# A change to a kernel

A Trainium2 kernel in raw Bass. Each change is traced through the code before it is run; then its result is given, and at the end why.

## The inputs

From the reference program:

~~~python
kernel_name = 'mk_lm_tower_d2_tok_ids512_r4_ae2697'
~~~

The reference program's inputs, by name, type and shape:

~~~text
x: int32 [1, 2048]
L0_tok_w: float32 [50257, 128]
L0_attn_w_qkv: float32 [128, 384]
L0_attn_w_proj: float32 [128, 128]
L0_ffn_gate_w: float32 [64, 128]
L0_ffn_w1: float32 [64, 128, 128]
L0_ffn_w3: float32 [64, 128, 128]
L0_ffn_w2: float32 [64, 128, 128]
L0_ffn_sw1: float32 [128, 352]
L0_ffn_sw3: float32 [128, 352]
L0_ffn_sw2: float32 [352, 128]
L1_attn_pe: float32 [2, 512, 128]
L1_attn_conv_w: float32 [128, 128, 3]
L1_attn_conv_b: float32 [128]
L1_attn_in_proj_w: float32 [384, 128]
L1_attn_in_proj_b: float32 [384]
L1_attn_out_proj_w: float32 [128, 128]
L1_attn_out_proj_b: float32 [128]
L1_attn_ln1_g: float32 [128]
L1_attn_ln1_b: float32 [128]
L1_attn_w1: float32 [256, 128]
L1_attn_b1: float32 [256]
L1_attn_w2: float32 [128, 256]
L1_attn_b2: float32 [128]
L1_attn_ln2_g: float32 [128]
L1_attn_ln2_b: float32 [128]
L1_ffn_router_w: float32 [128, 4]
L1_ffn_router_b: float32 [4]
L1_ffn_enc_w1: float32 [4, 128, 256]
L1_ffn_enc_b1: float32 [4, 256]
L1_ffn_enc_w2: float32 [4, 256, 256]
L1_ffn_enc_b2: float32 [4, 256]
L1_ffn_enc_g: float32 [4, 256]
L1_ffn_enc_beta: float32 [4, 256]
L1_ffn_attn_in_w: float32 [4, 256, 768]
L1_ffn_attn_in_b: float32 [4, 768]
L1_ffn_attn_out_w: float32 [4, 256, 256]
L1_ffn_attn_out_b: float32 [4, 256]
L1_ffn_lstm_wi_f: float32 [4, 256, 1024]
L1_ffn_lstm_wh_f: float32 [4, 256, 1024]
L1_ffn_lstm_b_f: float32 [4, 1024]
L1_ffn_lstm_wi_b: float32 [4, 256, 1024]
L1_ffn_lstm_wh_b: float32 [4, 256, 1024]
L1_ffn_lstm_b_b: float32 [4, 1024]
L1_ffn_sig_w1: float32 [4, 512, 256]
L1_ffn_sig_b1: float32 [4, 256]
L1_ffn_sig_w2: float32 [4, 256, 256]
L1_ffn_sig_b2: float32 [4, 256]
L1_ffn_tan_w1: float32 [4, 512, 256]
L1_ffn_tan_b1: float32 [4, 256]
L1_ffn_tan_w2: float32 [4, 256, 256]
L1_ffn_tan_b2: float32 [4, 256]
L1_ffn_dec_w1: float32 [4, 256, 256]
L1_ffn_dec_b1: float32 [4, 256]
L1_ffn_dec_w2: float32 [4, 256, 128]
L1_ffn_dec_b2: float32 [4, 128]
L1_ffn_dec_g: float32 [4, 128]
L1_ffn_dec_beta: float32 [4, 128]
~~~

## The kernel

This version passes the check below. Parts that the changes do not touch are left out, as marked.

~~~python
import numpy as np
from contextlib import ExitStack
import concourse.bass as bass
from concourse import mybir
# ... lines 5 to 10 stand in the diff
P = 128
T = 2048
D = 128
TILES = T // P
BLK = 512
BLKS = T // BLK
EPS = 1e-5
NEG = -1e30
HEADS = 8
HD = D // HEADS
class Core:
    def __init__(self, nc, ctx):
        self.nc = nc
        self.loaded = nc.alloc_semaphore("loaded")
        self.loaded_odd = nc.alloc_semaphore("loaded_odd")
        self.stored = nc.alloc_semaphore("stored")
        self.multiplied = nc.alloc_semaphore("multiplied")
        self.evacuated = nc.alloc_semaphore("evacuated")
        self.activated = nc.alloc_semaphore("activated")
        self.stepped = nc.alloc_semaphore("stepped")
        self.vectored = nc.alloc_semaphore("vectored")
        self.transposed = nc.alloc_semaphore("transposed")
        self.copied = nc.alloc_semaphore("copied")
        self.pooled = nc.alloc_semaphore("pooled")
        self.gathered = nc.alloc_semaphore("gathered")
        self.first, self.last = self.loaded.num, self.pooled.num
        self.count = 0
        self.psum = ctx.enter_context(nc.psum_tensor("banks", [P, 8, BLK], F32))
        self.ident = ctx.enter_context(nc.sbuf_tensor("ident", [P, P], F32))
# ... lines 40 to 42 left out
    def sb(self, mem, name, shape, dtype=F32):
        self.count += 1
        return mem.enter_context(self.nc.sbuf_tensor(f"{name}_{self.count}", shape, dtype))
    def clear(self):
        with self.nc.Block() as block:
            @block.vector
            def _(dve):
                dve.sem_clear(range(self.first, self.last + 1))
class Chain:
    def __init__(self, eng, sem):
        self.eng, self.sem, self.n = eng, sem, 0
    def __call__(self, ins):
        self.n += 1
        ins.then_inc(self.sem, 1)
        self.eng.wait_ge(self.sem, self.n)
def constants(c):
    nc = c.nc
    with nc.Block() as block:
        @block.gpsimd
        def _(pool):
            step = Chain(pool, c.pooled)
            step(nc.gpsimd.memset(c.ident[:, :], 0.0))
            step(nc.gpsimd.affine_select(out=c.ident[:, :], in_=c.ident[:, :], compare_op=ALU.not_equal,
                                         fill=1.0, base=0, pattern=[[-1, P]], channel_multiplier=1))
            step(nc.gpsimd.memset(c.identb[:, :], 0.0))
            step(nc.gpsimd.affine_select(out=c.identb[:, :], in_=c.identb[:, :], compare_op=ALU.not_equal,
                                         fill=1.0, base=0, pattern=[[-1, P]], channel_multiplier=1))
            step(nc.gpsimd.memset(c.headmask[:, :], 1.0))
            step(nc.gpsimd.affine_select(out=c.headmask[:, :], in_=c.headmask[:, :], compare_op=ALU.is_ge,
                                         fill=0.0, base=0, pattern=[[-HD, HEADS]], channel_multiplier=1))
            step(nc.gpsimd.affine_select(out=c.headmask[:, :], in_=c.headmask[:, :], compare_op=ALU.is_ge,
                                         fill=0.0, base=HD - 1, pattern=[[HD, HEADS]], channel_multiplier=-1))
# ... lines 75 to 79 left out
        def _(pool):
            nc.gpsimd.dma_start(idx[:, :], ids).then_inc(c.gathered, 16)
            pool.wait_ge(c.gathered, 16)
            for i in range(TILES):
                nc.gpsimd.indirect_dma_start(
                    out=c.x[:, i, :], out_offset=None, in_=table,
                    in_offset=bass.IndirectOffsetOnAxis(ap=idx[:, i:i + 1], axis=0),
                ).then_inc(c.gathered, 16)
            pool.wait_ge(c.gathered, 16 * (TILES + 1))
def normalize(c, src, dst, n, width, gamma=None, beta=None, loads=(), plus=None, residual=None):
    nc = c.nc
    with ExitStack() as mem:
# ... lines 92 to 95 left out
        block = mem.enter_context(nc.Block())
# ... lines 97 to 101 left out
        def _(sp):
            for to, frm in loads:
                sp.dma_start(to, frm).then_inc(c.loaded, 16)
            if loads:
                sp.wait_ge(c.loaded, 16 * len(loads))
        @block.vector
        def _(dve):
# ... lines 109 to 118 left out
            nc.vector.tensor_scalar(var[:, :], var[:, :], 1.0 / width, EPS, ALU.mult, ALU.add).then_inc(c.vectored, 1)
# ... lines 120 to 128 left out
        def _(act):
            act.wait_ge(c.vectored, 1)
            nc.scalar.activation(std[:, :], var[:, :], ACT.Sqrt).then_inc(c.activated, 1)
    c.clear()
def transpose_tiles(c, tiles):
    nc = c.nc
    with nc.Block() as block:
        @block.tensor
        def _(pe):
            for j, (sources, _) in enumerate(tiles):
                if j >= 8:
                    pe.wait_ge(c.evacuated, j - 7)
                for q, source in enumerate(sources):
                    last = nc.tensor.transpose(c.psum[:, j % 8, q * P:(q + 1) * P], source, c.ident[:, :])
                last.then_inc(c.transposed, 1)
        @block.scalar
        def _(act):
            for j, (sources, target) in enumerate(tiles):
                act.wait_ge(c.transposed, j + 1)
                nc.scalar.activation(target, c.psum[:, j % 8, :len(sources) * P], ACT.Copy).then_inc(c.evacuated, 1)
    c.clear()
def dense_features(c, xT, w, kt, mt, out, func, bias=None, loads=(), m_size=P):
    nc = c.nc
    jobs = [(m, b) for m in range(mt) for b in range(BLKS)]
    with nc.Block() as block:
        @block.sync
        def _(sp):
            for to, frm in loads:
                sp.dma_start(to, frm).then_inc(c.loaded, 16)
        @block.tensor
        def _(pe):
            if loads:
                pe.wait_ge(c.loaded, 16 * len(loads))
            for j, (m, b) in enumerate(jobs):
                if j >= 8:
                    pe.wait_ge(c.evacuated, j - 7)
                for k in range(kt):
                    last = nc.tensor.matmul(c.psum[0:m_size, j % 8, :], w(k, m), xT(k, b),
# ... lines 167 to 180 left out
def dense_tokens(c, xT, w, kt, cols, out, plus=None, loads=(), scale=None):
    nc = c.nc
    jobs = [(i, n) for i in range(TILES) for n in range(len(cols))]
    with nc.Block() as block:
        @block.sync
        def _(sp):
            for to, frm in loads:
                sp.dma_start(to, frm).then_inc(c.loaded, 16)
        @block.tensor
        def _(pe):
            if loads:
                pe.wait_ge(c.loaded, 16 * len(loads))
            for j, (i, n) in enumerate(jobs):
                if j >= 8:
                    pe.wait_ge(c.evacuated, j - 7)
                for k in range(kt):
                    last = nc.tensor.matmul(c.psum[:, j % 8, 0:cols[n]], xT(k, i), w(k, n),
# ... lines 198 to 227 left out
            def _(pool):
                step = Chain(pool, c.pooled)
                step(nc.gpsimd.memset(mask[:, :], 0.0))
                step(nc.gpsimd.affine_select(out=mask[:, :], in_=mask[:, :], compare_op=ALU.is_ge, fill=NEG,
                                             base=0, pattern=[[1, span * P]], channel_multiplier=-1))
                step(nc.gpsimd.affine_select(out=mask[:, :], in_=mask[:, :], compare_op=ALU.is_ge, fill=NEG,
                                             base=2 * w * P, pattern=[[-1, span * P]], channel_multiplier=1))
# ... lines 235 to 306 left out
        def sb(name, shape):
            return c.sb(mem, name, shape)
# ... lines 309 to 330 left out
        def _(dve):
            for h in range(HEADS):
                nc.vector.tensor_scalar(kTm[:, h, :], kT[:, :], c.headmask[:, h:h + 1], None, ALU.mult)
    c.clear()
EXPERTS0, TOPK, SHARED = 64, 8, 352
SHARED_PARTS = [(0, 128), (128, 128), (256, 96)]
def moe(c, gate_wT, w1, w3, w2, sw1, sw3, sw2):
    nc = c.nc
    with ExitStack() as mem:
        def sb(name, shape):
            return c.sb(mem, name, shape)
# ... lines 342 to 357 left out
        with nc.Block() as block:
            @block.vector
            def _(dve):
# ... lines 361 to 363 left out
                for i in range(TILES):
                    dve.wait_ge(c.vectored, i + 1)
                    last = nc.vector.match_replace(rest[:, i, :], best[:, i, :], logits[:, i, :], -3e38)
# ... lines 367 to 377 left out
            def _(act):
                act.wait_ge(c.stepped, 2)
                nc.scalar.activation(gate[:, :, :], gate[:, :, :], ACT.Exp).then_inc(c.activated, 1)
# ... lines 381 to 383 left out
def shared_expert(c, xT, s1, s3, s2):
    nc = c.nc
    parts = len(SHARED_PARTS)
# ... lines 387 to 392 left out
            def _(pe):
                for j, (m, b) in enumerate(jobs):
                    a, n = SHARED_PARTS[m]
                    if j >= 4:
                        pe.wait_ge(c.evacuated, j - 3)
                    nc.tensor.matmul(c.psum[0:n, 2 * (j % 4), :], s1[:, a:a + n], xT[:, b * BLK:(b + 1) * BLK],
                                     start=True, stop=True)
                    nc.tensor.matmul(c.psum[0:n, 2 * (j % 4) + 1, :], s3[:, a:a + n], xT[:, b * BLK:(b + 1) * BLK],
                                     start=True, stop=True).then_inc(c.multiplied, 1)
            @block.scalar
            def _(act):
                for j, (m, b) in enumerate(jobs):
                    n = SHARED_PARTS[m][1]
                    act.wait_ge(c.multiplied, j + 1)
                    if j >= 2:
                        act.wait_ge(c.evacuated, j - 1)
                    nc.scalar.activation(sig[0:n, j % 2, :], c.psum[0:n, 2 * (j % 4), :], ACT.Sigmoid).then_inc(c.activated, 1)
            @block.vector
            def _(dve):
                step = Chain(dve, c.stepped)
                for j, (m, b) in enumerate(jobs):
                    n = SHARED_PARTS[m][1]
                    h = hid[0:n, m, b * BLK:(b + 1) * BLK]
                    dve.wait_ge(c.activated, j + 1)
                    step(nc.vector.tensor_tensor(h, sig[0:n, j % 2, :], c.psum[0:n, 2 * (j % 4), :], ALU.mult))
                    nc.vector.tensor_tensor(h, h, c.psum[0:n, 2 * (j % 4) + 1, :], ALU.mult).then_inc(c.evacuated, 1)
# ... lines 419 to 422 left out
def routed_experts(c, xT, gate, w1, w3, w2):
# ... lines 424 to 426 left out
    with ExitStack() as mem:
# ... lines 428 to 434 left out
            def _(dve):
                dve.sem_inc(hidden, 2)
                dve.sem_inc(output, 6)
                dve.sem_inc(added, 4)
        with nc.Block() as block:
            @block.sync
            def _(sp):
                with sp.Fori(0, PAIRS) as pair:
                    for par in range(2):
                        sp.wait_ge(output, pair * 8 + (4 * par + 2))
                        for j, w in enumerate((w1, w3, w2)):
                            sp.dma_start(wt[:, par, j, :], w[bass.ds(pair * 2 + par, 1), :, :].rearrange("a p n -> p (a n)")
                                         ).then_inc(weights[par], 16)
            @block.tensor
            def _(pe):
# ... lines 450 to 458 left out
                def down(n0, pos):
# ... lines 460 to 462 left out
                    for t in range(4):
                        last = nc.tensor.matmul(c.psum[:, 4 + q, t * D:(t + 1) * D], hid[:, q, t * P:(t + 1) * P],
                                                wt[:, par, 2, :], start=True, stop=True)
                    last.then_inc(output, 1)
# ... lines 467 to 476 left out
            def _(act):
                with act.Fori(0, PAIRS) as pair:
                    for pos in range(8):
                        act.wait_ge(c.multiplied, pair * 8 + (pos + 1))
                        act.wait_ge(hidden, pair * 8 + (pos + 1))
                        nc.scalar.activation(sig[:, pos % 2, :], c.psum[:, 2 * (pos % 2), :], ACT.Sigmoid).then_inc(c.activated, 1)
            @block.vector
            def _(dve):
                def make_hidden(n0, pos):
                    q = pos % 2
                    dve.wait_ge(c.activated, n0 + pos + 1)
                    nc.vector.tensor_tensor(sig[:, q, :], sig[:, q, :], c.psum[:, 2 * q, :], ALU.mult).then_inc(c.stepped, 1)
                    dve.wait_ge(c.stepped, n0 + pos + 1)
                    dve.wait_ge(output, n0 + pos + 5)
                    nc.vector.tensor_tensor(hid[:, q, :], sig[:, q, :], c.psum[:, 2 * q + 1, :], ALU.mult).then_inc(hidden, 1)
                def add(n0, pos, e):
# ... lines 493 to 495 left out
                    for t in range(4):
                        i = 4 * b + t
                        last = nc.vector.scalar_tensor_tensor(
                            out=c.x[:, i, :], in0=c.psum[:, 4 + q, t * D:(t + 1) * D], scalar=gate[:, i, bass.ds(e, 1)],
                            in1=c.x[:, i, :], op0=ALU.mult, op1=ALU.add)
                    last.then_inc(added, 1)
# ... lines 502 to 511 left out
def layer1_attention(c, a):
    nc = c.nc
    with ExitStack() as mem:
        def sb(name, shape):
            return c.sb(mem, name, shape)
# ... lines 517 to 538 left out
            def _(dve):
                nc.vector.memset(xT[:, 0:1], 0.0)
                nc.vector.memset(xT[:, T + 1:T + 2], 0.0)
# ... lines 542 to 559 left out
        with nc.Block() as block:
            @block.vector
            def _(dve):
                nc.vector.tensor_tensor(h[:, :, :], h[:, :, :], out_b[:, :].unsqueeze(1).to_broadcast([P, TILES, D]), ALU.add)
# ... lines 564 to 567 left out
            dense_features(c, lambda k, b: cols(b), lambda k, m: w1[:, m * D:(m + 1) * D], 1, 2,
                           lambda m, b: hid[:, m, b * BLK:(b + 1) * BLK], ACT.Relu, bias=lambda m: b1[:, m:m + 1])
            dense_tokens(c, lambda k, i: hid[:, k, i * P:(i + 1) * P], lambda k, n: w2[:, k, :], 2, [D],
                         lambda i, n: h[:, i, :], plus=lambda i, n: b2[:, :])
        normalize(c, h[:, :, :], h[:, :, :], TILES, D, gamma=ln[:, 2, :], beta=ln[:, 3, :], plus=xn[:, :, :],
                  residual=c.x[:, :, :])
EXPERTS = 4
W = 256
KT = W // P
GROUPS = 4
GH = 4
PARTS = 6
STACK = PARTS * HD
# ... lines 581 to 586 stand in the diff
def expert_front(c, a, e, xT, zx):
    nc = c.nc
    with ExitStack() as mem:
        oT = c.sb(mem, "f_oT", [P, GROUPS, T])
        with ExitStack() as m1:
            qkv = c.sb(m1, "f_qkv", [P, TILES, 3 * W])
            with ExitStack() as m2:
                w1, b1 = c.sb(m2, "f_w1", [P, W]), c.sb(m2, "f_b1", [P, KT])
                w2, rows = c.sb(m2, "f_w2", [P, KT, W]), c.sb(m2, "f_rows", [P, 3, W])
                hid, h = c.sb(m2, "f_hid", [P, KT, T]), c.sb(m2, "f_h", [P, TILES, W])
                loads = [(w1[:, :], a["enc_w1"][e]), (b1[:, :], a["enc_b1"][e]), (w2[:, :, :], a["enc_w2"][e])]
                loads += [(rows[:, j, :], wide(a[n][e])) for j, n in enumerate(("enc_b2", "enc_g", "enc_beta"))]
                dense_features(c, lambda k, b: xT[:, b * BLK:(b + 1) * BLK], lambda k, m: w1[:, m * P:(m + 1) * P], 1, KT,
                               lambda m, b: hid[:, m, b * BLK:(b + 1) * BLK], ACT.Relu, bias=lambda m: b1[:, m:m + 1],
                               loads=loads)
                dense_tokens(c, lambda k, i: hid[:, k, i * P:(i + 1) * P], lambda k, n: w2[:, k, :], KT, [W],
                             lambda i, n: h[:, i, :], plus=lambda i, n: rows[:, 0, :])
                normalize(c, h[:, :, :], h[:, :, :], TILES, W, gamma=rows[:, 1, :], beta=rows[:, 2, :])
                transpose_tiles(c, [([h[:, 4 * b + q, k * P:(k + 1) * P] for q in range(4)], hid[:, k, b * BLK:(b + 1) * BLK])
                                    for k in range(KT) for b in range(BLKS)])
                with ExitStack() as m3:
                    win, bin_ = c.sb(m3, "f_in_w", [P, KT, 3 * W]), c.sb(m3, "f_in_b", [P, 3 * W])
                    at = [(0, BLK), (BLK, 3 * W)]
                    dense_tokens(c, lambda k, i: hid[:, k, i * P:(i + 1) * P], lambda k, n: win[:, k, at[n][0]:at[n][1]],
                                 KT, [y - x for x, y in at], lambda i, n: qkv[:, i, at[n][0]:at[n][1]],
                                 plus=lambda i, n: bin_[:, at[n][0]:at[n][1]],
# ... lines 613 to 615 left out
        wo, bo = c.sb(mem, "f_wo", [P, GROUPS, W]), c.sb(mem, "f_bo", [P, KT])
        with nc.Block() as block:
            @block.vector
            def _(dve):
                nc.vector.memset(wo[:, :, :], 0.0)
# ... lines 621 to 624 left out
        for d, way in enumerate("fb"):
            input_projection(c, hT, a["lstm_wi_" + way][e], a["lstm_b_" + way][e], zx[d], e)
def input_projection(c, hT, wi_dram, b_dram, zx, e):
    nc = c.nc
    with ExitStack() as mem:
        wi, bias = c.sb(mem, "p_wi", [P, KT, GATES]), c.sb(mem, "p_b", [P, GATES])
        stage = c.sb(mem, "p_stage", [P, 4, GATES])
        with nc.Block() as block:
            @block.sync
            def _(sp):
                sp.dma_start(wi[:, :, :], wi_dram).then_inc(c.loaded, 16)
                sp.dma_start(bias[:, :], wide(b_dram)).then_inc(c.loaded, 16)
                for i in range(TILES):
                    sp.wait_ge(c.evacuated, 2 * (i + 1))
                    sp.dma_start(zx[i * P:(i + 1) * P, :, bass.ds(e, 1), :].rearrange("t j c n -> t j (c n)"),
                                 stage[:, i % 4, :].rearrange("p (j n) -> p j n", j=4)).then_inc(c.stored, 16)
                    if i % 4 == 3:
                        sp.wait_ge(c.stored, 16 * (i + 1))
                        sp.sem_inc(c.pooled, 1)
            @block.tensor
            def _(pe):
                pe.wait_ge(c.loaded, 32)
                for j in range(2 * TILES):
# ... lines 648 to 650 left out
                    for k in range(KT):
                        last = nc.tensor.matmul(c.psum[:, j % 8, :], hT[:, k, i * P:(i + 1) * P],
                                                wi[:, k, n * BLK:(n + 1) * BLK], start=(k == 0), stop=(k == KT - 1))
                    last.then_inc(c.multiplied, 1)
            @block.vector
            def _(dve):
                dve.wait_ge(c.loaded, 32)
                for j in range(2 * TILES):
                    i, n = divmod(j, 2)
                    dve.wait_ge(c.multiplied, j + 1)
                    if j % 8 == 0 and j:
                        dve.wait_ge(c.pooled, j // 8)
                    nc.vector.tensor_tensor(stage[:, i % 4, n * BLK:(n + 1) * BLK], c.psum[:, j % 8, :],
                                            bias[:, n * BLK:(n + 1) * BLK], ALU.add).then_inc(c.evacuated, 1)
        c.clear()
def full_attention(c, qkv, oT):
    nc = c.nc
    with ExitStack() as mem:
        qs, ks = c.sb(mem, "g_qs", [P, GH, T], BF16), c.sb(mem, "g_ks", [P, GH, T], BF16)
        v4 = c.sb(mem, "g_v4", [P, TILES, GH, 32])
        sel = c.sb(mem, "g_sel", [P, GH, 32])
        neg = c.sb(mem, "g_neg_max", [P, TILES, GH])
        with nc.Block() as block:
            @block.gpsimd
            def _(pool):
                step = Chain(pool, c.pooled)
                step(nc.gpsimd.memset(sel[:, :, :], 0.0))
                step(nc.gpsimd.affine_select(out=sel[:, :, :], in_=sel[:, :, :], compare_op=ALU.not_equal, fill=1.0,
                                             base=-HD, pattern=[[-32, GH], [0, 32]], channel_multiplier=1))
                step(nc.gpsimd.memset(v4[:, :, :, HD:32], 0.0))
                step(nc.gpsimd.memset(v4[:, :, :, HD:HD + 1], 1.0))
            @block.vector
            def _(dve):
                nc.vector.memset(ks[STACK:STACK + 3, :, :], 1.0)
# ... lines 685 to 690 left out
def split_heads(c, qkv, qs, ks, v4, g):
    nc = c.nc
    with ExitStack() as mem:
# ... lines 694 to 698 left out
        def part(s, n):
# ... lines 700 to 702 left out
        with nc.Block() as block:
            @block.gpsimd
            def _(pool):
                nc.gpsimd.tensor_copy(v4[:, :, :, 0:HD], heads(qkv[:, :, bass.ds(g * (GH * HD) + 2 * W, GH * HD)]))
            @block.scalar
            def _(act):
                for level in range(3):
                    for s in range(2):
                        if level:
                            act.wait_ge(c.vectored, 2 * (level - 1) + s + 1)
# ... lines 713 to 715 left out
                for j, (h, half, s) in enumerate(jobs):
# ... lines 717 to 719 left out
                    nc.scalar.activation(ks[0:STACK, h, half * 1024:(half + 1) * 1024], bf[0:STACK, j % 8, :],
                                         ACT.Copy).then_inc(c.copied, 1)
            @block.vector
            def _(dve):
                done = 0
                for level in range(2):
                    for s in range(2):
# ... lines 727 to 729 left out
                        if level:
                            dve.wait_ge(c.vectored, s + 1)
                        nc.vector.tensor_tensor(heads(rest[s][:, :, :]), src, part(s, places[s][level][0]),
                                                ALU.subtract).then_inc(c.vectored, 1)
                for j, (h, half, s) in enumerate(jobs):
# ... lines 735 to 737 left out
                    nc.vector.tensor_copy(qs[0:STACK, h, half * 1024:(half + 1) * 1024], bf[0:STACK, j % 8, :]).then_inc(c.evacuated, 1)
            @block.tensor
            def _(pe):
                pe.wait_ge(c.activated, 12)
                for j, (h, half, s) in enumerate(jobs):
                    if j >= 8:
                        pe.wait_ge(c.copied if s else c.evacuated, (j - 8) // 2 + 1)
                    for q in range(8):
                        last = nc.tensor.transpose(bf[0:STACK, j % 8, q * P:(q + 1) * P], stacks[s][:, half * 8 + q, h, :],
                                                   c.identb[:, :])
                    last.then_inc(c.transposed, 1)
        c.clear()
def row_maxima(c, qs, ks, neg):
    nc = c.nc
    with ExitStack() as mem:
        parts = c.sb(mem, "r_parts", [P, TILES, GH, 4], BF16)
        rest = c.sb(mem, "r_rest", [P, TILES, GH])
        bf = c.psum[:, :, :].rearrange("p b f -> p (b f)").bitcast(BF16).rearrange("p (b f) -> p b f", b=8)
        with nc.Block() as block:
            @block.tensor
            def _(pe):
                for j in range(GH * TILES):
                    h, i = divmod(j, TILES)
                    if j >= 2:
                        pe.wait_ge(c.vectored, j - 1)
                    for b in range(BLKS):
                        last = nc.tensor.matmul(c.psum[:, 4 * (j % 2) + b, :], qs[0:STACK, h, i * P:(i + 1) * P],
                                                ks[0:STACK, h, b * BLK:(b + 1) * BLK], start=True, stop=True)
                    last.then_inc(c.multiplied, 1)
                pe.wait_ge(c.stepped, 5)
                pe.wait_ge(c.vectored, GH * TILES)
                for j in range(2 * GH):
                    h, half = divmod(j, 2)
                    for q in range(8):
                        last = nc.tensor.transpose(bf[STACK:STACK + 3, j, q * P:(q + 1) * P], parts[:, half * 8 + q, h, 0:3],
                                                   c.identb[:, :])
                    last.then_inc(c.transposed, 1)
            @block.vector
            def _(dve):
                for j in range(GH * TILES):
                    h, i = divmod(j, TILES)
                    dve.wait_ge(c.multiplied, j + 1)
                    nc.vector.tensor_reduce(neg[:, i, h:h + 1], c.psum[:, 4 * (j % 2):4 * (j % 2) + 4, :].rearrange("p b f -> p (b f)"),
                                            AX, ALU.max, negate=True).then_inc(c.vectored, 1)
                dve.wait_ge(c.vectored, GH * TILES)
# ... lines 783 to 789 left out
            def _(act):
                for j in range(2 * GH):
                    h, half = divmod(j, 2)
                    act.wait_ge(c.transposed, j + 1)
                    nc.scalar.activation(qs[STACK:STACK + 3, h, half * 1024:(half + 1) * 1024], bf[STACK:STACK + 3, j, :],
                                         ACT.Copy).then_inc(c.copied, 1)
        c.clear()
def attend(c, qs, ks, v4, sel, oT, g, b):
    nc = c.nc
    jobs, ahead, rows = 2 * TILES, 2, STACK + 3
    with ExitStack() as mem:
        probs = c.sb(mem, "t_probs", [P, 3, 2 * BLK])
        got, inv = c.sb(mem, "t_got", [P, BLK]), c.sb(mem, "t_inv", [P, BLK])
        with nc.Block() as block:
            @block.tensor
            def _(pe):
                def scores(n):
                    if n >= 3:
                        pe.wait_ge(c.activated, n - 2)
                    for two in range(2):
                        h = 2 * (n % 2) + two
                        last = nc.tensor.matmul(c.psum[:, 2 * (n % 3) + two, :], ks[0:rows, h, n // 2 * P:(n // 2 + 1) * P],
                                                qs[0:rows, h, bass.ds(b * BLK, BLK)], start=True, stop=True)
                    last.then_inc(c.multiplied, 1)
                for n in range(ahead):
                    scores(n)
                for n in range(jobs):
# ... lines 817 to 819 left out
                    for two in range(2):
                        h = 2 * (n % 2) + two
                        last = nc.tensor.matmul(c.psum[32 * h:32 * h + 32, 6, :], v4[:, n // 2, h, :],
                                                probs[:, n % 3, two * BLK:(two + 1) * BLK],
                                                start=(n < 2), stop=(n >= jobs - 2))
                    last.then_inc(c.copied, 1)
                pe.wait_ge(c.vectored, 1)
                nc.tensor.matmul(c.psum[:, 7, :], sel[:, :, :].rearrange("p h m -> p (h m)"), got[:, :],
                                 start=True, stop=True).then_inc(c.transposed, 1)
            @block.scalar
            def _(act):
                for n in range(jobs):
                    act.wait_ge(c.multiplied, n + 1)
                    if n >= 3:
                        act.wait_ge(c.copied, n - 2)
                    pair = c.psum[:, 2 * (n % 3):2 * (n % 3) + 2, :].rearrange("p a f -> p (a f)")
                    nc.scalar.activation(probs[:, n % 3, :], pair, ACT.Exp, scale=float(HD) ** -0.5).then_inc(c.activated, 1)
            @block.vector
            def _(dve):
                dve.wait_ge(c.copied, jobs)
                nc.vector.tensor_copy(got[:, :], c.psum[:, 6, :]).then_inc(c.vectored, 1)
                dve.wait_ge(c.transposed, 1)
                nc.vector.reciprocal(inv[:, :], c.psum[:, 7, :]).then_inc(c.vectored, 1)
                dve.wait_ge(c.vectored, 2)
                nc.vector.tensor_tensor(oT[:, bass.ds(g, 1), bass.ds(b * BLK, BLK)].rearrange("p a f -> p (a f)"),
                                        got[:, :], inv[:, :], ALU.mult)
        c.clear()
def lstms(c, a, zx, hist):
# ... lines 848 to 856 stand in the diff
        cell = c.sb(mem, "l_cell", [P, 2, UNITS])
        kept = c.sb(mem, "l_kept", [P, 2, UNITS])
        fresh = c.sb(mem, "l_fresh", [P, 2, UNITS])
        squashed = c.sb(mem, "l_squashed", [P, 2, UNITS])
# ... lines 861 to 898 stand in the diff
                for d in range(2):
                    dve.sem_inc(sems["summed"][d], 2 * CH)
                    dve.sem_inc(sems["kept"][d], 1)
        with nc.Block() as block:
            @block.sync
            def _(sp):
                with sp.Fori(0, steps // (2 * CH)) as pair:
                    for q in range(2):
                        for d in range(2):
                            at = pair * (2 * CH) + q * CH
                            sp.wait_ge(sems["summed"][d], at + CH)
                            first = at if d == 0 else at * (-1) + (steps - CH)
                            for j in range(4):
                                sp.dma_start(xin[32 * j:32 * j + EXPERTS, d, q, :, :],
                                             zx[d][bass.ds(first, CH), j, :, :].rearrange("t c n -> c t n")
# ... lines 914 to 934 stand in the diff
                                                h[:, d, u * 32:(u + 1) * 32],
                                                sel[:, half, :, :, :].rearrange("p k e f -> p (k e f)"), start=True, stop=True)
                    last.then_inc(sems["turned"][d], 1)
                products(0, None, 0)
                products(0, None, 1)
                products(1, None, 0)
                turn(0, 0)
                products(1, None, 1)
                with pe.Fori(1, steps) as s:
                    products(0, s, 0)
                    turn(1, s - 1)
                    products(0, s, 1)
                    products(1, s, 0)
                    turn(0, s)
                    products(1, s, 1)
                turn(1, steps - 1)
# ... lines 951 to 963 stand in the diff
                    return gates[:, d, n * UNITS:(n + 1) * UNITS]
                with dve.Fori(0, steps // (2 * CH)) as pair:
                    for q in range(2):
                        for d in range(2):
                            dve.wait_ge(xin_in[d][q], pair * 64 + 64)
                        dve.sem_inc(chunks, 1)
                        with dve.Fori(0, CH) as r:
                            s = pair * (2 * CH) + (r + q * CH)
# ... lines 972 to 980 stand in the diff
                                nc.vector.tensor_tensor(fresh[:, d, :], gate(d, 0), gate(d, 3), ALU.mult).then_inc(dve_step[d], 1)
                                dve.wait_ge(dve_step[d], s * 2 + 2)
                                nc.vector.tensor_tensor(cell[:, d, :], kept[:, d, :], fresh[:, d, :], ALU.add).then_inc(sems["cell_made"][d], 1)
# ... lines 984 to 1022 stand in the diff
        past = c.sb(mem, "b_past", [P, 2, KT, T])
        hid, gate, other = (c.sb(mem, n, [P, KT, T]) for n in ("b_hid", "b_gate", "b_other"))
        w1, w2 = c.sb(mem, "b_w1", [P, 2 * KT, W]), c.sb(mem, "b_w2", [P, KT, W])
        b1, b2 = c.sb(mem, "b_b1", [P, KT]), c.sb(mem, "b_b2", [P, KT])
        wd, rows = c.sb(mem, "b_wd", [P, KT, D]), c.sb(mem, "b_rows", [P, 3, D])
        def layer(src, w, kt, out, func, b, loads):
            dense_features(c, lambda k, n: src(k)[:, n * BLK:(n + 1) * BLK], lambda k, m: w[:, k, m * P:(m + 1) * P], kt, KT,
                           lambda m, n: out[:, m, n * BLK:(n + 1) * BLK], func, bias=lambda m: b[:, m:m + 1], loads=loads)
        first = [(past[:, d, k, :], hist[e, d, k, :, :]) for d in range(2) for k in range(KT)]
        for kind, func, out in (("sig", ACT.Sigmoid, gate), ("tan", ACT.Tanh, other)):
            layer(lambda k: past[:, k // KT, k % KT, :], w1, 2 * KT, hid, ACT.Relu, b1,
                  first + [(w1[:, :, :], a[kind + "_w1"][e]), (b1[:, :], a[kind + "_b1"][e]),
                           (w2[:, :, :], a[kind + "_w2"][e]), (b2[:, :], a[kind + "_b2"][e])])
            layer(lambda k: hid[:, k, :], w2, KT, out, func, b2, [])
            first = []
        with nc.Block() as block:
            @block.vector
            def _(dve):
                nc.vector.tensor_tensor(gate[:, :, :], gate[:, :, :], other[:, :, :], ALU.mult)
        layer(lambda k: gate[:, k, :], w2, KT, hid, ACT.Relu, b1,
              [(w2[:, :, :], a["dec_w1"][e]), (b1[:, :], a["dec_b1"][e]), (wd[:, :, :], a["dec_w2"][e])]
              + [(rows[:, j, :], wide(a[n][e])) for j, n in enumerate(("dec_b2", "dec_g", "dec_beta"))])
# ... lines 1045 to 1048 left out
        with nc.Block() as block:
            @block.vector
            def _(dve):
                step = Chain(dve, c.stepped)
                step(nc.vector.tensor_tensor(y, y, router[:, :, bass.ds(e, 1)].to_broadcast([P, TILES, D]), ALU.mult))
                step(nc.vector.tensor_tensor(c.x[:, :, :], c.x[:, :, :], y, ALU.add))
        c.clear()
def layer1_experts(c, a, zx, hist):
    nc = c.nc
    with ExitStack() as mem:
        router = c.sb(mem, "e_router", [P, TILES, EXPERTS])
        with ExitStack() as m1:
# ... lines 1061 to 1070 left out
            with nc.Block() as block:
# ... lines 1072 to 1074 left out
                def _(dve):
                    step = Chain(dve, c.stepped)
                    step(nc.vector.tensor_reduce(total[:, :], router[:, :, :], AX, ALU.max))
                    step(nc.vector.tensor_tensor(router[:, :, :], router[:, :, :], each(total[:, :]), ALU.subtract))
                    dve.wait_ge(c.activated, 1)
                    step(nc.vector.tensor_reduce(total[:, :], router[:, :, :], AX, ALU.add))
                    step(nc.vector.reciprocal(total[:, :], total[:, :]))
                    step(nc.vector.tensor_tensor(router[:, :, :], router[:, :, :], each(total[:, :]), ALU.mult))
                @block.scalar
                def _(act):
                    act.wait_ge(c.stepped, 2)
                    nc.scalar.activation(router[:, :, :], router[:, :, :], ACT.Exp).then_inc(c.activated, 1)
# ... lines 1087 to 1092 left out
def program(nc, a):
    with ExitStack() as ctx:
        c = Core(nc, ctx)
        zx = [nc.dram_tensor(f"projections_{d}", (T, 4, EXPERTS, W), F32).ap() for d in range(2)]
        hist = nc.dram_tensor("hidden_states", (EXPERTS, 2, KT, P, T), F32).ap()
# ... lines 1098 to 1103 left out
        with nc.Block() as block:
            @block.sync
            def _(sp):
                sp.dma_start(a["out"].rearrange("a (i p) d -> p (a i) d", p=P), c.x[:, :, :]).then_inc(c.stored, 16)
                sp.wait_ge(c.stored, 16)
# ... lines 1109 to 1140 left out
    for way in "fb":
# ... lines 1142 to 1158 left out
~~~

## The check

Each version is built for the chip and then run in the instruction-level simulator with its race detector on. The run must end, and the outputs must be finite and agree with the reference within bounds. A version can fail by a data race, a semaphore race, a deadlock, NaN or inf, wrong values, a read of memory that it has not written, or a refusal by the build. The simulator fills memory that was never written with NaN and refuses most reads of bytes that still belong to an earlier tile.

## Change 1, to the kernel above

~~~diff
--- before.py
+++ after.py
@@ -5,6 +5,7 @@
 from concourse.alu_op_type import AluOpType as ALU
 F32 = mybir.dt.float32
 BF16 = mybir.dt.bfloat16
+F16 = mybir.dt.float16
 I32 = mybir.dt.int32
 ACT = mybir.ActivationFunctionType
 AX = mybir.AxisListType.X
@@ -581,6 +582,8 @@
 GATES = 4 * W
 UNITS = W // 4
 CH = 8
+FULL = 2.0 ** 14
+TURN_AT = 16
 SUPER = 64
 def wide(row):
     return row.partition_broadcast(P)
@@ -848,9 +851,15 @@
     nc = c.nc
     steps = T
     with ExitStack() as mem:
-        wh = c.sb(mem, "l_wh", [P, 2, EXPERTS, KT, GATES])
+        wh = c.sb(mem, "l_wh", [P, 2, 2, EXPERTS, KT, GATES], F16)
+        raw = c.sb(mem, "l_raw", [P, 2, KT, GATES])
+        top = c.sb(mem, "l_top", [P, 2, EXPERTS])
+        scale = c.sb(mem, "l_scale", [P, 2, EXPERTS])
+        owner = c.sb(mem, "l_owner", [P, 4, EXPERTS])
+        own = c.sb(mem, "l_own", [P, 4, EXPERTS])
+        descale = c.sb(mem, "l_descale", [P, 2])
         sel = c.sb(mem, "l_sel", [P, 2, KT, EXPERTS, EXPERTS])
-        state = c.sb(mem, "l_state", [P, 2, KT, EXPERTS, 32])
+        state = c.sb(mem, "l_state", [P, 2, 2, KT, EXPERTS, 32], F16)
         xin = c.sb(mem, "l_xin", [P, 2, 2, CH, W])
         z = c.sb(mem, "l_z", [P, 2, W])
         gates = c.sb(mem, "l_gates", [P, 2, W])
@@ -861,38 +870,66 @@
         h = c.sb(mem, "l_h", [P, 2, UNITS])
         past = c.sb(mem, "l_past", [P, 2, 2, KT, EXPERTS, SUPER])
         sems = {}
-        for what in ("summed", "z_made", "gated", "cell_made", "squashed", "h_made", "turned", "state_made", "kept"):
+        for what in ("summed", "z_made", "gated", "cell_made", "squashed", "h_made", "turned", "state_hi", "state_lo", "kept"):
             sems[what] = [nc.alloc_semaphore(f"{what}_{d}") for d in range(2)]
         dve_step = [nc.alloc_semaphore(f"products_{d}") for d in range(2)]
         xin_in = [[nc.alloc_semaphore(f"xin_{d}_{q}") for q in range(2)] for d in range(2)]
         past_out = [nc.alloc_semaphore(f"past_{q}") for q in range(2)]
-        wh_in = nc.alloc_semaphore("wh_in")
+        wh_in = [nc.alloc_semaphore(f"wh_in_{q}") for q in range(2)]
+        split = nc.alloc_semaphore("weights_split")
         ready = nc.alloc_semaphore("constants_made")
         chunks = nc.alloc_semaphore("chunks_begun")
         with nc.Block() as block:
+            chains = [(d, e) for d in range(2) for e in range(EXPERTS)]
             @block.sync
             def _(sp):
-                for d, way in enumerate("fb"):
-                    for e in range(EXPERTS):
-                        sp.dma_start(wh[:, d, e, :, :], a["lstm_wh_" + way][e]).then_inc(wh_in, 16)
-                sp.wait_ge(wh_in, 16 * 2 * EXPERTS)
-            @block.vector
-            def _(dve):
-                nc.vector.memset(state[:, :, :, :, :], 0.0)
+                for n, (d, e) in enumerate(chains):
+                    if n >= 2:
+                        sp.wait_ge(split, n - 1)
+                    sp.dma_start(raw[:, n % 2, :, :], a["lstm_wh_" + "fb"[d]][e]).then_inc(wh_in[n % 2], 16)
+            @block.vector
+            def _(dve):
+                nc.vector.memset(state[:, :, :, :, :, :], 0.0)
                 nc.vector.memset(cell[:, :, :], 0.0)
                 nc.vector.memset(h[:, :, :], 0.0)
                 nc.vector.memset(xin[:, :, :, :, :], 0.0)
+                step = Chain(dve, c.stepped)
+                for n, (d, e) in enumerate(chains):
+                    w, size, s = raw[:, n % 2, :, :], top[:, d, e:e + 1], scale[:, d, e:e + 1]
+                    dve.wait_ge(wh_in[n % 2], 16 * (n // 2 + 1))
+                    step(nc.vector.tensor_reduce(s, w, mybir.AxisListType.XY, ALU.max, apply_absolute_value=True))
+                    nc.vector.tensor_scalar(s, s, 1e-30, None, ALU.max).then_inc(c.vectored, 1)
+                    dve.wait_ge(c.pooled, n + 1)
+                    step(nc.vector.tensor_scalar(size.bitcast(I32), size.bitcast(I32), 0x7F800000, None, ALU.bitwise_and))
+                    step(nc.vector.reciprocal(s, size))
+                    step(nc.vector.tensor_scalar(s, s, FULL, None, ALU.mult))
+                    step(nc.vector.tensor_scalar(wh[:, 0, d, e, :, :], w, s, None, ALU.mult))
+                    nc.vector.scalar_tensor_tensor(out=wh[:, 1, d, e, :, :], in0=w, scalar=s, in1=wh[:, 0, d, e, :, :],
+                                                   op0=ALU.mult, op1=ALU.subtract).then_inc(split, 1)
+                dve.wait_ge(ready, 7)
+                for d in range(2):
+                    step(nc.vector.tensor_tensor(own[:, :, :], owner[:, :, :],
+                                                 top[:, d, :].unsqueeze(1).to_broadcast([P, 4, EXPERTS]), ALU.mult))
+                    step(nc.vector.tensor_reduce(descale[:, d:d + 1], own[:, :, :], mybir.AxisListType.XY, ALU.add))
+                step(nc.vector.tensor_scalar(descale[:, :], descale[:, :], FULL ** -2, None, ALU.mult))
             @block.gpsimd
             def _(pool):
                 step = Chain(pool, ready)
                 step(nc.gpsimd.memset(sel[:, :, :, :, :], 0.0))
                 for half in range(2):
                     step(nc.gpsimd.affine_select(
-                        out=sel[:, half, :, :, :], in_=sel[:, half, :, :, :], compare_op=ALU.not_equal, fill=1.0,
+                        out=sel[:, half, :, :, :], in_=sel[:, half, :, :, :], compare_op=ALU.not_equal, fill=FULL,
                         base=-32 * half, pattern=[[-64, KT], [-1, EXPERTS], [0, EXPERTS]], channel_multiplier=1))
                     step(nc.gpsimd.affine_select(
                         out=sel[:, half, :, :, :], in_=sel[:, half, :, :, :], compare_op=ALU.is_equal, fill=0.0,
                         base=0, pattern=[[0, KT], [1, EXPERTS], [-1, EXPERTS]], channel_multiplier=0))
+                step(nc.gpsimd.memset(owner[:, :, :], 0.0))
+                step(nc.gpsimd.affine_select(out=owner[:, :, :], in_=owner[:, :, :], compare_op=ALU.not_equal, fill=1.0,
+                                             base=0, pattern=[[-32, 4], [-1, EXPERTS]], channel_multiplier=1))
+                for n, (d, e) in enumerate(chains):
+                    pool.wait_ge(c.vectored, n + 1)
+                    nc.gpsimd.partition_all_reduce(top[:, d, e:e + 1], scale[:, d, e:e + 1], P,
+                                                   bass.bass_isa.ReduceOp.max).then_inc(c.pooled, 1)
         with nc.Block() as block:
             @block.vector
             def _(dve):
@@ -914,21 +951,25 @@
                                              ).then_inc(xin_in[d][q], 16)
             @block.tensor
             def _(pe):
-                half_way = 5 * KT * EXPERTS // 8
-                def products(d, s, part):
-                    if part == 0 and s is not None:
-                        pe.wait_ge(sems["state_made"][d], s)
+                terms = [(p, w, e, k) for p, w in ((0, 0), (0, 1), (1, 0)) for e in range(EXPERTS) for k in range(KT)]
+                middle = TURN_AT
+                def products(d, s, half):
+                    if half == 0 and s is not None:
+                        pe.wait_ge(sems["state_hi"][d], s)
                         pe.wait_ge(sems["summed"][d], s + 2 * CH)
-                    for n in range(half_way) if part == 0 else range(half_way, EXPERTS * KT):
-                        e, k = divmod(n, KT)
+                    for n in range(middle) if half == 0 else range(middle, len(terms)):
+                        p, w, e, k = terms[n]
+                        if s is not None and p == 1 and terms[n - 1][0] == 0:
+                            pe.wait_ge(sems["state_lo"][d], s)
                         for j in range(4):
-                            last = nc.tensor.matmul(c.psum[32 * j:32 * j + 32, d, 0:W], state[:, d, k, e, :],
-                                                    wh[:, d, e, k, j * W:(j + 1) * W],
-                                                    start=(n == 0), stop=(n == EXPERTS * KT - 1))
-                    if part == 1:
+                            last = nc.tensor.matmul(c.psum[32 * j:32 * j + 32, d, 0:W], state[:, d, p, k, e, :],
+                                                    wh[:, w, d, e, k, j * W:(j + 1) * W],
+                                                    start=(n == 0), stop=(n == len(terms) - 1))
+                    if half == 1:
                         last.then_inc(sems["z_made"][d], 1)
                 def turn(d, s):
                     pe.wait_ge(sems["h_made"][d], s + 1)
+                    pe.wait_ge(sems["kept"][d], s + 1)
                     for q in range(4):
                         half, u = divmod(q, 2)
                         last = nc.tensor.matmul(c.psum[32 * q:32 * q + 32, 2 + d, 0:KT * EXPERTS * EXPERTS],
@@ -951,13 +992,28 @@
             @block.scalar
             def _(act):
                 nc.scalar.activation(squashed[:, :, :], h[:, :, :], ACT.Sigmoid)
-                with act.Fori(0, steps) as s:
-                    for d in range(2):
-                        act.wait_ge(sems["summed"][d], s + (2 * CH + 1))
-                        nc.scalar.activation(gates[:, d, 0:3 * UNITS], z[:, d, 0:3 * UNITS], ACT.Sigmoid).then_inc(sems["gated"][d], 1)
-                        nc.scalar.activation(gates[:, d, 3 * UNITS:W], z[:, d, 3 * UNITS:W], ACT.Tanh).then_inc(sems["gated"][d], 1)
-                        act.wait_ge(sems["cell_made"][d], s + 1)
-                        nc.scalar.activation(squashed[:, d, :], cell[:, d, :], ACT.Tanh).then_inc(sems["squashed"][d], 1)
+                def chunk(big, q, first):
+                    if not first:
+                        act.wait_ge(past_out[q], big * 64)
+                        act.sem_inc(chunks, 1)
+                    with act.Fori(0, SUPER) as r:
+                        s = big * (2 * SUPER) + (r + q * SUPER)
+                        for d in range(2):
+                            act.wait_ge(sems["summed"][d], s + (2 * CH + 1))
+                            nc.scalar.activation(gates[:, d, 0:3 * UNITS], z[:, d, 0:3 * UNITS], ACT.Sigmoid).then_inc(sems["gated"][d], 1)
+                            nc.scalar.activation(gates[:, d, 3 * UNITS:W], z[:, d, 3 * UNITS:W], ACT.Tanh).then_inc(sems["gated"][d], 1)
+                            act.wait_ge(sems["cell_made"][d], s + 1)
+                            nc.scalar.activation(squashed[:, d, :], cell[:, d, :], ACT.Tanh).then_inc(sems["squashed"][d], 1)
+                            at = r if d == 0 else r * (-1) + (SUPER - 1)
+                            diagonal = c.psum[:, 2 + d, 0:KT * EXPERTS * EXPERTS].rearrange("p (k f) -> p k f", k=KT)[:, :, ::EXPERTS + 1]
+                            act.wait_ge(sems["turned"][d], s + 1)
+                            nc.scalar.activation(past[:, d, q, :, :, bass.ds(at, 1)].rearrange("p k e a -> p k (e a)"),
+                                                 diagonal, ACT.Copy, scale=1.0 / FULL).then_inc(sems["kept"][d], 1)
+                chunk(0, 0, True)
+                chunk(0, 1, True)
+                with act.Fori(1, steps // (2 * SUPER)) as big:
+                    chunk(big, 0, False)
+                    chunk(big, 1, False)
             @block.vector
             def _(dve):
                 def gate(d, n):
@@ -972,9 +1028,10 @@
                             for d in range(2):
                                 at = r if d == 0 else r * (-1) + (CH - 1)
                                 dve.wait_ge(sems["z_made"][d], s + 1)
-                                nc.vector.tensor_tensor(z[:, d, :], c.psum[:, d, 0:W],
-                                                        xin[:, d, q, bass.ds(at, 1), :].rearrange("p a n -> p (a n)"),
-                                                        ALU.add).then_inc(sems["summed"][d], 1)
+                                nc.vector.scalar_tensor_tensor(
+                                    out=z[:, d, :], in0=c.psum[:, d, 0:W], scalar=descale[:, d:d + 1],
+                                    in1=xin[:, d, q, bass.ds(at, 1), :].rearrange("p a n -> p (a n)"),
+                                    op0=ALU.mult, op1=ALU.add).then_inc(sems["summed"][d], 1)
                                 dve.wait_ge(sems["gated"][d], s * 2 + 1)
                                 nc.vector.tensor_tensor(kept[:, d, :], gate(d, 1), cell[:, d, :], ALU.mult).then_inc(dve_step[d], 1)
                                 dve.wait_ge(sems["gated"][d], s * 2 + 2)
@@ -984,39 +1041,24 @@
                                 dve.wait_ge(sems["squashed"][d], s + 1)
                                 nc.vector.tensor_tensor(h[:, d, :], gate(d, 2), squashed[:, d, :], ALU.mult).then_inc(sems["h_made"][d], 1)
                                 dve.wait_ge(sems["turned"][d], s + 1)
-                                dve.wait_ge(sems["kept"][d], s + 1)
-                                nc.vector.tensor_copy(state[:, d, :, :, 0:EXPERTS].rearrange("p k e f -> p (k e) f"),
-                                                      c.psum[:, 2 + d, 0:KT * EXPERTS * EXPERTS].rearrange("p (a f) -> p a f", f=EXPERTS)
-                                                      ).then_inc(sems["state_made"][d], 1)
+                                turned = c.psum[:, 2 + d, 0:KT * EXPERTS * EXPERTS].rearrange("p (a f) -> p a f", f=EXPERTS)
+                                parts = [state[:, d, p, :, :, 0:EXPERTS].rearrange("p k e f -> p (k e) f") for p in range(2)]
+                                nc.vector.tensor_copy(parts[0], turned).then_inc(sems["state_hi"][d], 1)
+                                dve.wait_ge(sems["state_hi"][d], s + 1)
+                                nc.vector.tensor_tensor(parts[1], turned, parts[0], ALU.subtract).then_inc(sems["state_lo"][d], 1)
             @block.gpsimd
             def _(pool):
-                def chunk(big, q, first):
-                    if not first:
-                        pool.wait_ge(past_out[q], big * 64)
-                        pool.sem_inc(chunks, 1)
-                    with pool.Fori(0, SUPER) as r:
-                        s = big * (2 * SUPER) + (r + q * SUPER)
+                with pool.Fori(0, steps // (2 * SUPER)) as big:
+                    for q in range(2):
                         for d in range(2):
-                            at = r if d == 0 else r * (-1) + (SUPER - 1)
-                            pool.wait_ge(sems["state_made"][d], s + 1)
-                            diagonal = state[:, d, :, :, :].rearrange("p k e f -> p k (e f)")[:, :, 0:(EXPERTS - 1) * 33 + 1:33]
-                            nc.gpsimd.tensor_copy(past[:, d, q, :, :, bass.ds(at, 1)].rearrange("p k e a -> p k (e a)"),
-                                                  diagonal).then_inc(sems["kept"][d], 1)
-                    for d in range(2):
-                        at = big * (2 * SUPER) + q * SUPER
-                        t0 = at if d == 0 else at * (-1) + (steps - SUPER)
-                        pool.wait_ge(sems["kept"][d], at + (SUPER + 1))
-                        for k in range(KT):
-                            nc.gpsimd.dma_start(hist[:, d, k, :, bass.ds(t0, SUPER)].rearrange("e p t -> p e t"),
-                                                past[:, d, q, k, :, :]).then_inc(past_out[q], 16)
-                rounds = steps // (2 * SUPER)
-                chunk(0, 0, True)
-                chunk(0, 1, True)
-                with pool.Fori(1, rounds) as big:
-                    chunk(big, 0, False)
-                    chunk(big, 1, False)
+                            at = big * (2 * SUPER) + q * SUPER
+                            t0 = at if d == 0 else at * (-1) + (steps - SUPER)
+                            pool.wait_ge(sems["kept"][d], at + (SUPER + 1))
+                            for k in range(KT):
+                                nc.gpsimd.dma_start(hist[:, d, k, :, bass.ds(t0, SUPER)].rearrange("e p t -> p e t"),
+                                                    past[:, d, q, k, :, :]).then_inc(past_out[q], 16)
                 for q in range(2):
-                    pool.wait_ge(past_out[q], rounds * 64)
+                    pool.wait_ge(past_out[q], steps // (2 * SUPER) * 64)
 def expert_back(c, a, e, hist, router):
     nc = c.nc
     with ExitStack() as mem:
~~~

### Trace

1. Hunks in order.
- `F16`, `FULL = 2**14`, `TURN_AT = 16` added.
- `wh` and `state` become fp16 with a hi/lo axis; new `raw`, `top`, `scale`, `owner`, `own`, `descale`.
- Semaphores: `state_made` becomes `state_hi`/`state_lo`; `wh_in` is two; `split` is new.
- Setup block: SP loads `raw` slots; DVE splits weights using `c.stepped`, `c.vectored`, `c.pooled`; Pool fills `sel` with `FULL`, makes `owner`, runs `partition_all_reduce`.
- PE: 24 `terms` into bank d; `turn` (bank 2+d) gains a wait on `kept`.
- ACT: chunk loops; copies the diagonal of bank 2+d into `past`, increments `kept`.
- DVE: `z` uses `descale`; the wait on `kept` is removed; two reads of bank 2+d write `state`.
- Pool: only the `hist` DMAs remain.

2. Space. `wh` is 2·2·4·2·1024·2 B = 64 KiB, as the fp32 version was. `raw` adds 2·2·1024·4 B = 16 KiB. `state` stays 2 KiB. `xin` is 32 KiB, `past` 8 KiB. The caller's live tensors are left out, so no total can be formed; the local sum is near 130 KiB.

3. Slots of `raw`. Load n goes to slot n % 2 after `split >= n - 1`. For n = 2 this needs split 1, raised by the `scalar_tensor_tensor` of chain 0, the last reader of slot 0. For n = 7 it needs 6, chain 5, slot 1. DVE waits `wh_in[n % 2] >= 16 * (n // 2 + 1)`: 16, 16, 32, up to 64 for n = 7. Each semaphore has one DMA in flight. The reuse is ordered.

4. DVE and Pool handshake. DVE reduces into `s` (stepped), clamps it and raises `vectored` to n+1. Pool waits n+1, reads `scale`, writes `top`, raises `pooled`. DVE waits `pooled >= n + 1` before touching `size` and before `reciprocal(s, size)` overwrites `s`. The counts need `stepped`, `vectored` and `pooled` at 0 on entry; the caller's lines are left out. `ready` counts 1 + 4 + 2 = 7, matching `dve.wait_ge(ready, 7)` before `owner` is read. `top` is complete by then, as each mask was stepped.

5. Leftover counts. The setup block does not call `c.clear()`. After it, `stepped` is 8·5 + 5 = 45, `vectored` and `pooled` are 8. Does a later user start from these? `expert_back` begins with `dense_features`, whose tail is left out, so whether a clear precedes `Chain(dve, c.stepped)` is not visible. This would come after the recurrence in any case.

6. Values. `size` is the power of two at or below the largest weight, so `w * s` stays below 2·2^14 = 32768, inside fp16. The turned state is h·2^14 with |h| < 1. `owner[p, j, e]` is 1 where p = 32j + e, so `descale` holds `top`·2^-28 on those partitions and 0 elsewhere. The product (h·2^14)(w·2^14/top)·descale returns h·w. The omitted lo·lo term is about 2^-22 relative. The diagonal slice `::5` over 16 columns picks 0, 5, 10, 15, shape [P, 2, 4], matching `past`. The arithmetic is consistent.

7. PE accumulation. `terms` has 3·4·2 = 24 entries; 0..15 have p = 0, 16..23 have p = 1. Half 1 starts at n = 16 with `terms[15][0] == 0`, so `state_lo >= s` is waited there. `start=(n == 0)` is set once per quadrant of bank d. The Trainium skill, page "PSUM — Partial Sum Buffer", says a first matmul clears bits only for its bank and written quadrants, so the four j groups are independent.

8. Overwrite of `state`. The DVE copy at step s follows `turned >= s + 1`. `turn(d, s)` needs `h_made`, which follows `z_made`, raised by the last matmul of `products(d, s, 1)`. The reads of old `state` have completed by that chain.

9. Rewrite of bank 2+d by `turn`. `kept` starts at 1. `turn(d, s)` waits `kept >= s + 1`: 1 at s = 0, 2 at s = 1 (ACT's copy of step 0), 2048 at s = 2047. DVE's reads of step s−1 are covered since `products(d, s, 1)` waits `state_lo >= s` earlier on PE. The write is guarded against both readers.

10. The readers of bank 2+d against each other. ACT: `act.wait_ge(sems["turned"][d], s + 1)`, then the Copy of `diagonal` from `c.psum[:, 2 + d, ...]`, all 128 partitions. DVE: `dve.wait_ge(sems["turned"][d], s + 1)`, then `tensor_copy(parts[0], turned)` and `tensor_tensor(parts[1], turned, parts[0])` from the same bank and partitions. Is either ordered after the other? At s = 0, d = 0, `turned[0]` reaches 1 and releases both engines. ACT's prior waits (`summed`, `cell_made`) come before DVE's reads. DVE's old wait `kept >= s + 1` is removed, and it would only have covered step s−1. ACT waits on neither `state_hi` nor `state_lo`. ACT's next wait, `summed[1]`, comes after its copy. The same holds at s = 1000 and s = 2047. The Trainium skill, page "PSUM — Partial Sum Buffer", states that two engines on one bank and quadrant at once collide, ScalarE read against VectorE read included. In the earlier version Pool read the diagonal from SBUF, so DVE was the bank's only reader. This is an unordered bank conflict on bank 2, first at step 0.

11. Deadlock. ACT at (s, 0) waits `turned[0]`. PE order is products(0,s,0), turn(1,s−1), products(0,s,1), products(1,s,0), turn(0,s), products(1,s,1). turn(0,s) needs `h_made[0]`, from DVE after `squashed`, from ACT before its `turned` wait. turn(1,s−1) needs `kept[1] >= s`, ACT's copy of step s−2. products(1,s,0) needs `state_hi[1] >= s`, after turn(1,s−1). No cycle forms.

12. `past` and the DMAs. Pool waits `kept >= at + 65`, the 64 copies of the chunk plus the seed. Each chunk adds 4·16 = 64 to `past_out[q]`. ACT waits `big * 64` before refilling slot q: 64 at big = 1, 960 at big = 15. New DMAs of that slot need ACT's later copies, so the count cannot be filled early. The final wait is 1024.

13. Legality. Each new DVE op has one PSUM tensor input. Both matmul operands are fp16. Pool touches no PSUM. On `partition_all_reduce` the Trainium skill does not say.

14. Weighing. Counts, slots and values close. Step 5 rests on unseen lines and falls later. The fault the printed lines show is step 10: ScalarE and VectorE, released by the same `turned` increment, read bank 2+d with nothing between them. The forecast is a PSUM bank conflict at the first step of the recurrence.

Verdict before the run: it fails with a data race (chance of passing: 24 in 100).

### Result

The version failed with a data race.

~~~text
PsumBankConflict: PSUM bank conflict (core 0): Activation READ(banks) and the earlier DVE READ(banks) both use PSUM bank 2, partitions 0-31, and nothing orders them: the earlier instruction is DVE instruction #4147 and engine Activation is only synchronized with DVE instructions through #4146.
Prior Instruction I-8608 : DVE TensorCopy wait:S[turned_0]>=R[DVE_tmp_8583] out=[dt.float16@l_state_135_set:[[1024, 128], [32, 8], [1, 4]]] in=[dt.float32@banks_set+1024:[[4096, 128], [1, 32]]]  update:S[state_hi_0]++1
Current Instruction I-8404 : ACT Activation out=[dt.float32@l_past_144_set:R[Activation_tmp_8402][[2048, 128], [64, 8]]] in=[dt.float32@banks_set+1024:[[4096, 128], [16, 2], [5, 4]], 0, 0.00006103515625, 0] func=ActivationFunctionType.Copy  update:S[kept_0]++1
~~~

## Trying a fix

Step 10 found this: ACT I-8404, the diagonal Copy raising `kept_0`, and DVE I-8608, the TensorCopy raising `state_hi_0`, both read bank 2, partitions 0-31, after `turned_0`. ACT must follow both DVE reads, so it waits on `state_lo`, for either d.

~~~diff
--- before.py
+++ after.py
@@ -1007,5 +1007,5 @@
                             at = r if d == 0 else r * (-1) + (SUPER - 1)
                             diagonal = c.psum[:, 2 + d, 0:KT * EXPERTS * EXPERTS].rearrange("p (k f) -> p k f", k=KT)[:, :, ::EXPERTS + 1]
-                            act.wait_ge(sems["turned"][d], s + 1)
+                            act.wait_ge(sems["state_lo"][d], s + 1)
                             nc.scalar.activation(past[:, d, q, :, :, bass.ds(at, 1)].rearrange("p k e a -> p k (e a)"),
                                                  diagonal, ACT.Copy, scale=1.0 / FULL).then_inc(sems["kept"][d], 1)
~~~

`state_lo[d]` reaches s + 1 only after DVE's second read, itself behind `turned`. ACT's copy then follows both readers and the matmuls, and `kept` holds back the next `turn`. DVE needs nothing further from ACT before raising `state_lo`, so no cycle appears. No space is added. The remaining risk is a later fault never reached before: fp16 accuracy over 2048 steps, or the leftover counts of `stepped`, which are likely cleared in unseen lines. Chance of passing: 86 in 100.

The patched version passed the check.

The pass confirms that the wait closes the bank conflict on both d; the patched version was not run on a chip. It cures the fault: the diagonal copy can no longer overlap either VectorE read of that step. "ACT must follow both DVE reads" is too strong: VectorE could instead wait on the matching `kept` count before its reads. That leftover counts are "likely cleared" is a guess at left-out lines.

## Why change 1 failed

The rule that decides the case is in the Trainium skill, page "PSUM — Partial Sum Buffer": two engines must not access one bank and quadrant at once, read against read included. Waiting on the same producer orders each reader after the matmuls but not against the other. In the earlier kernel VectorE was the bank's only reader, and Pool took the diagonal from `state` in SBUF after `state_made`.

On a chip (not run), that page says an overlap raises `PSUM_COLLISION` and colliding readers mostly get wrong data.

The trace in hindsight. Step 10 decided it. Step 13 is worded too widely, with no effect on the verdict: the new VectorE operations of the setup block have no PSUM input, which still meets the rule of at most one, and fp16 operands hold for the `products` matmuls, while `turn` still multiplies the fp32 `h` and `sel`. Step 5 (leftover `stepped` 45, `vectored` and `pooled` 8) rested on left-out lines, as did the space total in step 2 and the entry counts in step 4; step 13 left `partition_all_reduce` open. The patched version differs in ScalarE's wait alone and keeps all of these, so none fails the check; that pass says nothing about the chip.

To carry over. When a change gives a PSUM bank a second reading engine on the same quadrant, check that the reads of one are ordered, directly or through other waits, after those of the other; both waiting on the producer's semaphore orders each after the write but not against each other.
